# A change to a kernel

A Trainium2 kernel in raw Bass. Each change is traced through the code before it is run; then its result is given, and at the end why.

## The inputs

From the reference program:

~~~python
kernel_name = 'mk_seq_postln_d4_jaxref_r8_66d21c'
~~~

The reference program's inputs, by name, type and shape:

~~~text
L0_attn_tokens: float32 [8, 256, 128]
L0_attn_norm_w: float32 [128]
L0_attn_a: float32 [16, 64, 64]
L0_attn_b: float32 [16, 8, 64]
L0_attn_c: float32 [16, 64, 8]
L0_attn_skip: float32 [16, 8]
L0_attn_w_out: float32 [128, 128]
L0_attn_b_out: float32 [128]
L0_ffn_router_w: float32 [8, 128]
L0_ffn_w1: float32 [8, 128, 256]
L0_ffn_w2: float32 [8, 256, 128]
L1_attn_latent_queries: float32 [1, 64, 16, 8]
L1_attn_W_k: float32 [128, 128]
L1_attn_W_v: float32 [128, 128]
L1_attn_W_g: float32 [1024, 128]
L1_attn_W_p: float32 [128, 128]
L1_ffn_gate_w: float32 [64, 128]
L1_ffn_gate_bias: float32 [64]
L1_ffn_eg_w: float32 [64, 64, 128]
L1_ffn_eu_w: float32 [64, 64, 128]
L1_ffn_ed_w: float32 [64, 128, 64]
L1_ffn_sg_w: float32 [128, 128]
L1_ffn_su_w: float32 [128, 128]
L1_ffn_sd_w: float32 [128, 128]
L2_attn_Wq: float32 [128, 128]
L2_attn_Wk: float32 [128, 128]
L2_attn_Wv: float32 [128, 256]
L2_attn_Wg: float32 [128, 256]
L2_attn_Wgk: float32 [128, 4]
L2_attn_bgk: float32 [4]
L2_attn_Wo: float32 [256, 128]
L2_attn_gnorm_w: float32 [64]
L2_ffn_router_w: float32 [160, 128]
L2_ffn_expert_bias: float32 [160]
L2_ffn_w_gate: float32 [160, 64, 128]
L2_ffn_w_down: float32 [160, 128, 64]
L2_ffn_w_gate_shared: float32 [64, 128]
L2_ffn_w_down_shared: float32 [128, 64]
L3_attn_ln1_w: float32 [6, 128]
L3_attn_ln1_b: float32 [6, 128]
L3_attn_wq: float32 [6, 128, 128]
L3_attn_wk: float32 [6, 128, 128]
L3_attn_wv: float32 [6, 128, 128]
L3_attn_wo: float32 [6, 128, 128]
L3_attn_bo: float32 [6, 128]
L3_attn_ln2_w: float32 [6, 128]
L3_attn_ln2_b: float32 [6, 128]
L3_attn_w1: float32 [6, 128, 512]
L3_attn_w2: float32 [6, 512, 128]
L3_ffn_router_prob: float32 [4, 256, 4]
L3_ffn_norm_w: float32 [128]
L3_ffn_norm_b: float32 [128]
L3_ffn_q_w: float32 [128, 128]
L3_ffn_q_b: float32 [128]
L3_ffn_k_w: float32 [128, 128]
L3_ffn_k_b: float32 [128]
L3_ffn_v_w: float32 [128, 128]
L3_ffn_v_b: float32 [128]
L3_ffn_o_w: float32 [128, 128]
L3_ffn_o_b: float32 [128]
~~~

## The kernel

This version passes the check below. Parts that the changes do not touch are left out, as marked.

~~~python
from contextlib import ExitStack
import numpy as np
import concourse.bass as bass
from concourse import mybir
STAGES = '01234567'
F32 = mybir.dt.float32
BF16 = mybir.dt.bfloat16
F16 = mybir.dt.float16
ALU = mybir.AluOpType
ACT = mybir.ActivationFunctionType
AX = mybir.AxisListType
B, T, C = 8, 256, 128
N = B * T
P = 128
NT = N // P
NQ = 4
QW = N // NQ
LN_EPS = 1e-5
class Sems:
    def __init__(self, nc):
        self.nc, self.n, self.held = nc, 0, []
    def new(self, *names):
        out = []
        for name in names:
            guard = self.nc.semaphore(f"{name}_{self.n}")
            out.append(guard.__enter__())
            self.held.append((guard, out[-1]))
            self.n += 1
        return out if len(out) > 1 else out[0]
    def clear(self, first=0):
        nums = sorted(s.num for _, s in self.held[first:])
        run = 0
        for n in range(1, len(nums) + 1):
            if n == len(nums) or nums[n] != nums[n - 1] + 1:
                self.nc.gpsimd.sem_clear(range(nums[run], nums[n - 1] + 1))
                run = n
        self.nc.all_engine_barrier()
    def give_back(self):
        self.clear()
        for guard, _ in self.held:
            guard.__exit__(None, None, None)
# ... lines 42 to 48 stand in the diff
    G = NT // 4
    HT = NT // 2
    ps, ident = S.psum, S.ident
    with (nc.sbuf_tensor(f"ln_stat{S.sems.n}", [P, NT, 6], F32) as stats,
          nc.sbuf_tensor(f"ln_mv{S.sems.n}", [P, NT, 2], F32) as mv,
          nc.sbuf_tensor(f"ln_sd{S.sems.n}", [P, NT], F32) as std,
          nc.sbuf_tensor(f"ln_rs{S.sems.n}", [P, NT], F32) as rstd,
# ... lines 56 to 61 left out
        def _(pe):
            for g in range(G):
                for j in range(4):
                    i = 4 * g + j
                    last = nc.tensor.transpose(ps[:, g, j * C:(j + 1) * C], src[:, i * P:(i + 1) * P], ident[:])
                last.then_inc(rows_in, 1)
            if out is None:
                for g in range(G):
                    wait_normed(pe, g)
                    for j in range(4):
                        last = nc.tensor.transpose(ps[:, G + g, j * P:(j + 1) * P], rows[:, 4 * g + j, :], ident[:])
                    last.then_inc(back, 1)
# ... lines 74 to 117 left out
        def _(act):
            for h in range(2):
                half = slice(h * HT, (h + 1) * HT)
                act.wait_ge(aggr_s, h + 1)
                nc.scalar.activation(std[:, half], mv[:, half, 1], ACT.Sqrt, bias=S.eps_ap(eps)).then_inc(std_s, 1)
                g = 2 * h + 1
                act.wait_ge(shift_s, h + 1)
                for i in range(4 * g, 4 * g + 4):
# ... lines 126 to 133 stand in the diff
                    q = dst[:, g * QW:(g + 1) * QW]
                    if gain is None:
# ... lines 136 to 139 left out
        def _(engine):
            if pool is not None:
                pool(engine)
        @block.sync
        def _(sp):
            if sync is not None:
                sync(sp)
            if out is not None:
                rows_out = out.rearrange("b t c -> (b t) c").rearrange("(i p) c -> p i c", p=P)
                for g in range(G):
                    wait_normed(sp, g)
                    sp.dma_start(rows_out[:, 4 * g:4 * g + 4, :], rows[:, 4 * g:4 * g + 4, :]).then_inc(stored, 16)
                sp.wait_ge(stored, 16 * G)
def l0_attn(nc, S, A):
    NP, GP, K = 8, 4, 16
# ... lines 155 to 158 left out
    with ExitStack() as ctx:
        def sb(name, shape, dt=F32):
            return ctx.enter_context(nc.sbuf_tensor(name, shape, dt))
        rows = sb("rn_rows", [P, NT, C])
# ... lines 163 to 167 left out
        cols = sb("rn_cols", [P, 3])
# ... lines 169 to 184 left out
        block = ctx.enter_context(nc.Block(no_gpsimd_drain=True))
        at_hi, at_lo, c_hi, c_lo = [w_parts[:, n] for n in range(4)]
# ... lines 187 to 192 stand in the diff
            "rms_raw_up", "rms_base", "rms_sq", "rms_std", "rms_rstd", "rms_scaled", "rms_rows_up")
        xhi_s, xn_s, xlo_s, at_s, athi_s, atlo_s, bhi_s, b_s_done, chi_s, c_done = S.sems.new(
# ... lines 195 to 217 left out
        def _(sp):
# ... lines 219 to 231 left out
            for g in range(4):
# ... lines 233 to 237 left out
                            .then_inc(xs_got[g], 16)
# ... lines 239 to 244 stand in the diff
            pool.wait_ge(b_got, 16)
            nc.gpsimd.tensor_copy(b_s[:], b_w[:]).then_inc(bhi_s, 1)
            pool.wait_ge(bhi_s, 1)
            nc.gpsimd.tensor_tensor(b_s[32:64], b_w[32:64], b_s[32:64], ALU.subtract).then_inc(b_s_done, 1)
            pool.wait_ge(b_s_done, 1)
            pool.wait_ge(c_got, 16)
            nc.gpsimd.tensor_copy(c_hi, c_w[:]).then_inc(chi_s, 1)
            pool.wait_ge(chi_s, 1)
            nc.gpsimd.tensor_tensor(c_lo, c_w[:], c_hi, ALU.subtract).then_inc(c_done, 1)
# ... lines 254 to 416 left out
class Router:
    def __init__(self, nc, S, ctx, tag, E, EX, rows, w_router, top_k, score, weigh, bias=None, groups=None):
        def sb(name, shape, dt=F32):
            return ctx.enter_context(nc.sbuf_tensor(f"{tag}_{name}", shape, dt))
        self.nc, self.S, self.E, self.EX, self.rows, self.w_router, self.top_k = nc, S, E, EX, rows, w_router, top_k
# ... lines 422 to 436 stand in the diff
    def turned(self, n):
        h, c, q = self.turns[n]
# ... lines 439 to 451 stand in the diff
            if i % 2:
                last.then_inc(self.logits, 1)
        pe.wait_ge(self.score_s, NT // 2)
# ... lines 455 to 467 left out
        nc, ps, E = self.nc, self.S.psum, self.E
        halves = self.halves
# ... lines 470 to 496 left out
    def vector(self, dve):
        nc, ps, E, top_k = self.nc, self.S.psum, self.E, self.top_k
        sc, raw, comb = self.sc, self.raw, self.comb
        count = [0]
        def step(ins):
            count[0] += 1
            ins.then_inc(self.step_s, 1)
            dve.wait_ge(self.step_s, count[0])
        def choose(h, values, width, k, taken, into):
# ... lines 506 to 513 left out
            for i in tiles:
                last = nc.vector.match_replace(into[:, i, :], want[:, i, :], values[:, i, :], taken)
# ... lines 516 to 524 stand in the diff
                    last = nc.vector.tensor_tensor(raw[:, 2 * b:2 * b + 2, :],
                                                   ps[:, b, 0:2 * E].rearrange("p (i e) -> p i e", e=E),
                                                   self.bias_sb[:].unsqueeze(1).broadcast_to([P, 2, E]), ALU.add)\
                        .then_inc(self.score_s, 1)
                dve.wait_ge(self.score_s, 4 * h + 4)
# ... lines 530 to 536 stand in the diff
                step(nc.vector.tensor_tensor(self.gmask[:, half, :], self.replaced[:, half, 0:8], self.gsc[:, half, 0:8],
# ... lines 538 to 570 left out
        weights(1)
        for n in range(0, len(self.turns), 2):
# ... lines 573 to 579 stand in the diff
    NB = 3 if gated else 4
    ON_POOL = () if gated else ()
    ON_DVE = tuple(n for n in range(NQ) if n not in ON_POOL)
    ps = S.psum
    acc = [ps[:, n, :] for n in range(NQ)]
    gate_done, up_done, act_done, hu_done, hw_done, hi_done, lo_dve, lo_pool, down_done, split_hi, split_done, \
        split_start = S.sems.new(*(f"{tag}_{n}" for n in ("gate", "up", "act", "hu", "hw", "hi", "lo_dve", "lo_pool", "down",
# ... lines 587 to 592 stand in the diff
    comb = sb("comb", [P, UB, N], F32)
    stage = sb("stage", [P, UB, COLS], F32)
    w_hi, w_lo = sb("whi", [P, UB, COLS], F16), sb("wlo", [P, UB, COLS], F16)
# ... lines 596 to 616 left out
    def wait_low(engine, at, k):
        s, n = k // NQ, k % NQ
        lo, own = (lo_pool, ON_POOL) if n in ON_POOL else (lo_dve, ON_DVE)
        engine.wait_ge(lo, at(s, len(own), own.index(n) + 1))
# ... lines 621 to 633 stand in the diff
            with sp.Fori(0, U // UB - 1) as j:
                for s in range(UB):
                    sp.wait_ge(split_done, j * UB + (s + 1))
# ... lines 637 to 641 left out
        def _(pool):
# ... lines 643 to 648 left out
            def body(at, turn, first):
                for s in range(UB):
# ... lines 651 to 656 left out
                    nc.gpsimd.tensor_tensor(w_lo[:, s, :], stage[:, s, :], w_hi[:, s, :], ALU.subtract)\
                        .then_inc(split_done, 1)
                    for n in ON_POOL:
                        if not first or s > 0:
                            low(at, NQ * (s - 1) + n)
# ... lines 662 to 667 stand in the diff
            def product(out, cols, s, n):
                cut = slice(n * QW, (n + 1) * QW)
# ... lines 670 to 725 left out
        def _(dve):
# ... lines 727 to 731 left out
            def body(at, turn, first):
                for k in range(NQ * UB):
# ... lines 734 to 745 left out
                    if (n - 1) % NQ in ON_DVE and (not first or k >= 1):
                        low(at, k - 1)
# ... lines 748 to 766 stand in the diff
# ... lines 767 to 779 left out
def split_on(dve, sem, count, hi, lo, full):
    nc = dve.bass
    nc.vector.tensor_copy(hi, full).then_inc(sem, 1)
    dve.wait_ge(sem, count)
    return nc.vector.tensor_tensor(lo, full, hi, ALU.subtract)
def products(nc, out, lhs, rhs, first=True, last=True, skip=False):
# ... lines 786 to 789 left out
def l1_attn(nc, S, A):
    H, L, D, CH = 16, 64, 8, 128
    NCH = T // CH
    NP = H // 2
    VW = 2 * D + 2
# ... lines 795 to 807 stand in the diff
          nc.sbuf_tensor("la_athi", [P, B, NP, VW], F16) as at_hi,
          nc.sbuf_tensor("la_atlo", [P, B, NP, VW], F16) as at_lo,
          nc.sbuf_tensor("la_wT", [P, N], F32) as wT):
        def cols(a, n=P):
            return w_hi[:, a:a + n], w_lo[:, a:a + n]
# ... lines 813 to 833 stand in the diff
                        last = products(nc, ps[:, 2 * half + n, :], wk, (seen[0][:, cut], seen[1][:, cut]))
                    last.then_inc(k_up, 1)
                for b in range(B):
                    if b >= 4:
                        pe.wait_ge(done_s, b - 3)
                    for n in range(NCH):
                        last = products(nc, ps[n * L:(n + 1) * L, 4 + b % 4, 0:P], (seen[0][:, b, n], seen[1][:, b, n]),
                                        W_V)
                    last.then_inc(v_up, 1)
            @block.scalar
            def _(act):
                for b in range(B):
                    act.wait_ge(v_up, b + 1)
                    for n in range(NCH):
                        r = slice(n * L, (n + 1) * L)
                        last = nc.scalar.activation(v_hi[r, b, :, n, 0:2 * D],
                                                    ps[r, 4 + b % 4, 0:P].rearrange("p (c d) -> p c d", c=NP), ACT.Copy)
                    last.then_inc(v_high, 1)
            @block.vector
            def _(dve):
                for n in range(NCH):
                    r, other = slice(n * L, (n + 1) * L), slice((1 - n) * L, (2 - n) * L)
                    nc.vector.memset(v_hi[other, :, :, n, :], 0.0)
# ... lines 857 to 864 stand in the diff
                    for m, t in enumerate((kc, kr)):
# ... lines 866 to 885 left out
        s_up, mx_s, sub_s, exp_s, t_up, t_hi, t_lo, o_up, at_s, small = S.sems.new(
            *(f"lb_{n}" for n in ("s_up", "max", "sub", "exp", "t_up", "t_hi", "t_lo", "o_up", "at", "small")))
# ... lines 888 to 930 left out
            def _(act):
                def step(j, k):
                    if live(j, k - 1, B):
                        wait(act, t_up, j, k)
                        wait(act, o_up, j, k - 2)
                        nc.scalar.activation(pt_hi[:, (k - 1) % 2, :], turned, ACT.Copy).then_inc(t_hi, 1)
                    if live(j, k, B):
                        wait(act, sub_s, j, k + 1)
                        wait(act, t_up, j, k - 1)
                        nc.scalar.activation(e[:, k % 2, :], z[:, k % 2, :], ACT.Exp, scale=SC).then_inc(exp_s, 1)
                pipeline(act, B, 1, step)
# ... lines 942 to 981 left out
        g_up, mx_s, sub_s, exp_s, t_up, t_hi, t_lo, o_up, rec_s, row_s, w_up, w_out = S.sems.new(
            *(f"lc_{n}" for n in ("g_up", "max", "sub", "exp", "t_up", "t_hi", "t_lo", "o_up", "rec", "row", "w_up",
                                  "w_out")))
# ... lines 985 to 1024 left out
            def _(act):
                def step(j, k):
                    if live(j, k - 1, NT):
                        wait(act, t_up, j, k)
                        wait(act, o_up, j, k - 2)
                        nc.scalar.activation(et_hi[:, (k - 1) % 2, :], turned, ACT.Copy).then_inc(t_hi, 1)
                    if live(j, k, NT):
                        wait(act, sub_s, j, k + 1)
                        wait(act, t_up, j, k - 1)
                        nc.scalar.activation(e[:, k % 2, :], z[:, k % 2, :], ACT.Exp, scale=SC).then_inc(exp_s, 1)
                    if live(j, k - 3, NT):
                        wait(act, w_up, j, k - 2)
                        nc.scalar.activation(wT[:, bass.ds(j * (2 * P) + (k - 3) * P, P)], ps[:, 7, 0:P], ACT.Copy)\
                            .then_inc(w_out, 1)
                pipeline(act, NT, 3, step)
# ... lines 1040 to 1073 left out
            def _(dve):
                split_on(dve, wp_s, 1, wt_hi[:], wt_lo[:], wT[:]).then_inc(wp_s, 1)
                for n in range(NQ):
                    cut = slice(n * QW, (n + 1) * QW)
                    dve.wait_ge(y_up, n + 1)
                    nc.vector.tensor_tensor(S.rT[:, cut], S.xT[:, cut], ps[:, n, :], ALU.add)
            @block.tensor
            def _(pe):
                pe.wait_ge(wp_s, 2)
                for n in range(NQ):
                    cut = slice(n * QW, (n + 1) * QW)
                    products(nc, ps[:, n, :], W_P, (wt_hi[:, cut], wt_lo[:, cut])).then_inc(y_up, 1)
def l2_attn(nc, S, A):
    H, DK, DV = 4, 32, 64
    HV = H * DV
    TB = T // P
    PAIRS = 3 * P
    ps = S.psum
    WN = 2 * P + 2 * HV + H
    with ExitStack() as ctx:
        def sb(name, shape, dt):
            return ctx.enter_context(nc.sbuf_tensor(name, shape, dt))
        q_hi = sb("lg_qhi", [P, H, N], F16)
        q_lo = sb("lg_qlo", [P, H, N], F16)
        k_hi = sb("lg_khi", [P, N], F16)
# ... lines 1099 to 1104 left out
        ms = sb("lg_ms", [P, NT, H], F32)
# ... lines 1106 to 1125 stand in the diff
              nc.Block(no_gpsimd_drain=True) as block):
# ... lines 1127 to 1145 stand in the diff
                    products(nc, ps[:, 4 + n, :], W_K, x).then_inc(qk_up, 1)
# ... lines 1147 to 1166 left out
            def _(act):
# ... lines 1168 to 1175 left out
                for i in range(NT):
# ... lines 1177 to 1179 left out
                    nc.scalar.activation(gate[:, i, :], ps[:, a + 1, 0:HV], ACT.Silu).then_inc(v_high, 1)
                act.wait_ge(z_s, 1)
                nc.scalar.activation(e[:], za[:], ACT.Exp).then_inc(e_s, 1)
                act.wait_ge(e_s, 1)
# ... lines 1184 to 1191 stand in the diff
                for n in range(NQ):
                    cut = slice(n * QW, (n + 1) * QW)
                    dve.wait_ge(qk_hi, n + 1)
# ... lines 1195 to 1219 left out
        gs_up, sc_up, dec_s, exp_s, at_s, hi_s, lo_s, o_up, sq_s, og_s = S.sems.new(
            *(f"lh_{n}" for n in ("gs_up", "sc_up", "dec", "exp", "at", "hi", "lo", "o_up", "sq", "og")))
        U = 2 * H
# ... lines 1223 to 1321 left out
            def _(act):
                nc.scalar.activation(sd[:], ms[:], ACT.Sqrt, bias=S.eps_ap(1e-5), scale=1.0 / DV).then_inc(sd_s, 1)
                for n in range(NQ):
                    act.wait_ge(t_up, n + 1)
                    nc.scalar.activation(on_hi[:, n], ps[:, 2 * (n % 2):2 * (n % 2) + 2, :], ACT.Copy).then_inc(t_hi, 1)
# ... lines 1327 to 1362 left out
def l3_attn(nc, S, A):
# ... lines 1364 to 1370 stand in the diff
    ps = S.psum
# ... lines 1372 to 1380 stand in the diff
        rows, ke, v, kr, qt = (sb(f"lj_{n}", [P, N]) for n in ("rows", "ke", "v", "kr", "qt"))
# ... lines 1382 to 1385 left out
        block = ctx.enter_context(nc.Block(no_gpsimd_drain=True))
        y, x_hi, x_lo, xT = S.rT, S.x_hi, S.x_lo, S.xT
        in_rows, in_stats, in_aggr, in_log, in_rstd, in_normed, in_back, in_y, in_hi, in_lo = [
            S.sems.new(f"la_{n}", f"lb_{n}") for n in ("rows", "stats", "aggr", "log", "rstd", "normed", "back", "y", "hi", "lo")]
        in_shift = S.sems.new("la_shift")
        k_up, q_up, k_max, q_max, q_sub, k_exp, q_exp, v_up, kt_up, v_on, kt_on, q_sum, q_rec, q_on = S.sems.new(
            *(f"lk_{n}" for n in ("k_up", "q_up", "k_max", "q_max", "q_sub", "k_exp", "q_exp", "v_up", "kt_up", "v_on",
                                  "kt_on", "q_sum", "q_rec", "q_on")))
        c_up, c_on, qt_up, qt_on, w_up, k_recs, w_on, y_up, x_att = S.sems.new(
# ... lines 1395 to 1402 stand in the diff
        def turns():
# ... lines 1404 to 1422 left out
        STEP = dict(aT=0, ast=1, ars=2, ash=3, anm=4, abk=5, ay=6, alo=6, K=8, Q=8, kmax=8, qmax=8, qsub=9,
# ... lines 1424 to 1427 left out
                    split=(26, 29, 32))
# ... lines 1429 to 1457 stand in the diff
                    s, m = at
# ... lines 1459 to 1473 left out
                if layer == DEPTH - 1 and step == STEP["both"]:
                    pool.wait_ge(x_att, nth(layer, g))
# ... lines 1476 to 1481 stand in the diff
                top, low = home(g)
# ... lines 1483 to 1500 left out
                    last.then_inc(in_back[s], 1)
# ... lines 1502 to 1515 stand in the diff
                if step == STEP["Q"]:
# ... lines 1517 to 1557 left out
                if step == STEP["mix"]:
                    pe.wait_ge(in_lo[1], nth(layer, g))
                    pe.wait_ge(mix_low, layer + 1)
                    products(nc, top, (mix_hi[:], mix_lo[:]), x, last=False, skip=True)
                for k in range(FF):
# ... lines 1563 to 1575 stand in the diff
                            last.then_inc(down, 1)
# ... lines 1577 to 1583 stand in the diff
                at = norm_at(layer, step, "rs")
# ... lines 1585 to 1633 left out
                for k in range(FF):
                    if step == STEP[f"r{k}"]:
                        act.wait_ge(up[k], nth(layer, g))
# ... lines 1637 to 1643 stand in the diff
                at = norm_at(layer, step, "st")
# ... lines 1645 to 1713 left out
def l3_ffn(nc, S, A):
    H, DH, E = 8, 16, 4
    HG, QT = H // 4, T // E
    TB = T // P
# ... lines 1718 to 1733 stand in the diff
# ... lines 1734 to 1738 left out
# ... lines 1739 to 1767 stand in the diff
            S.sems.new(*(f"lq_{n}" for n in (
                "q_up", "k_up", "v_up", "q_hi", "k_hi", "q_lo", "k_lo", "v_on", "s_up", "max", "neg_hi", "neg", "neg_up",
                "neg_on", "t_up", "exp")))
        u_up, u_on, sums_up, logs_s, rec_s, o_s, o_hi_s, o_lo_s, y_up, y_on = S.sems.new(*(f"lq_{n}" for n in (
            "u_up", "u_on", "sums_up", "logs", "rec", "o", "o_hi", "o_lo", "y_up", "y_on")))
        block = ctx.enter_context(nc.Block(no_gpsimd_drain=True))
# ... lines 1774 to 1994 left out
def build(nc, A, out):
    S = State()
    S.sems = Sems(nc)
    S.eps = [1e-5, 1e-4, 1.0]
    with (nc.psum_tensor("ps", [P, 8, 512], F32) as ps,
          nc.sbuf_tensor("xT", [P, N], F32) as xT,
          nc.sbuf_tensor("rT", [P, N], F32) as rT,
          nc.sbuf_tensor("x_hi", [P, N], F16) as x_hi,
# ... lines 2003 to 2015 stand in the diff
            if k != STAGES[-1]:
                S.sems.give_back()
def layout(I):
    bf16 = mybir.dt.np(BF16)
    L = {}
# ... lines 2021 to 2055 left out
    L["m2_w"] = np.concatenate([ups(eg), downs(ed)], axis=2)
# ... lines 2057 to 2072 left out
    L["la_mask"] = np.tile(np.where(seen, 0.0, -1e30), (1, 8)).astype(bf16)
# ... lines 2074 to 2082 left out
    L["lg_norm"] = np.tile(I["L2_attn_gnorm_w"], 2)[:, None]
# ... lines 2084 to 2086 left out
    later = np.where(upto > 0, 0.0, -1e30).astype(bf16)
# ... lines 2088 to 2098 left out
    def first(w, n, both=False):
# ... lines 2100 to 2120 left out
def kernel(**inputs):
    import concourse.bacc as _bacc
    from concourse.bass_utils import run_bass_kernel_spmd as _run
    I = {k: np.asarray(v) for k, v in inputs.items()}
    L = layout(I)
    nc = _bacc.Bacc("TRN2", target_bir_lowering=False, num_devices=1)
    arrays, A = {}, {}
# ... lines 2128 to 2130 left out
        A[name] = nc.dram_tensor(f"in_{name}", a.shape, mybir.dt.from_np(a.dtype), kind="ExternalInput").ap()
    for name, rows in (("m0_shares", 8), ("m1_shares", 64), ("m2_shares", 160)):
        A[name] = nc.dram_tensor(name, (rows, N), F32).ap()
# ... lines 2134 to 2137 left out
~~~

## The check

Each version is built for the chip and then run in the instruction-level simulator with its race detector on. The run must end, and the outputs must be finite and agree with the reference within bounds. A version can fail by a data race, a semaphore race, a deadlock, NaN or inf, wrong values, a read of memory that it has not written, or a refusal by the build. The simulator fills memory that was never written with NaN and refuses most reads of bytes that still belong to an earlier tile.

## Change 1, to the kernel above

~~~diff
--- before.py
+++ after.py
@@ -42,7 +42,7 @@
         self.held = []
 class State:
     pass
-def layernorm_phase(nc, S, src, dst, eps=LN_EPS, gain=None, shift=None, out=None, sync=None, pool=None, ready=None):
+def layernorm_phase(nc, S, src, dst, eps=LN_EPS, gain=None, shift=None, out=None, sync=None, pool=None):
     rows_in, stats_s, aggr_s, std_s, rstd_s, shift_s, normed_dve, normed_act, back, stored, turned, high_s = S.sems.new(
         "ln_rows_in", "ln_stats", "ln_aggr", "ln_std", "ln_rstd", "ln_shift", "ln_normed_dve", "ln_normed_act",
         "ln_back", "ln_stored", "ln_turned", "ln_high")
@@ -126,8 +126,6 @@
                     last = nc.scalar.activation(rows[:, i, :], ps[:, g, i % 4 * C:(i % 4 + 1) * C], ACT.Identity,
                                                 bias=shifts[:, i:i + 1], scale=rstd[:, i:i + 1])
                 last.then_inc(normed_act, 1)
-            if ready is not None:
-                act.wait_ge(*ready)
             if out is None:
                 for g in range(G):
                     act.wait_ge(back, g + 1)
@@ -187,6 +185,8 @@
         norm_w, skip, b_out = cols[:, 0:1], cols[:, 1:2], cols[:, 2:3]
         id_got, idb_got, a_got, b_got, c_got, o_got = S.sems.new(
             "load_ident", "load_identb", "rnn_a_got", "rnn_b_got", "rnn_c_got", "rnn_o_got")
+        kept_got = S.sems.new("kept_got")
+        kept = [name for name in S.kept if not name.endswith(("_hi", "_lo"))]
         rows_got = [S.sems.new(f"load_rows{g}") for g in range(4)]
         xs_got = [S.sems.new(f"rnn_xs_got{g}") for g in range(4)]
         raw_up, base_s, sq_s, std_s, rstd_s, xr_s, rows_s = S.sems.new(
@@ -239,6 +239,9 @@
                 sp.wait_ge(xlo_s, g + 1)
                 for q in range(4):
                     sp.dma_start(xs_v[64:96, q, :, cut], lo_v[32 * q:32 * q + 32, :, cut]).then_inc(xs_got[g], 16)
+            for name in kept:
+                sp.dma_start(S.kept[name][:], A[name]).then_inc(kept_got, 16)
+            sp.wait_ge(kept_got, 16 * len(kept))
             sp.wait_ge(idb_got, 16)
         @block.gpsimd
         def _(pool):
@@ -422,15 +425,15 @@
         self.score, self.weigh, self.bias, self.groups = score, weigh, bias, groups
         self.chunks = [slice(c, min(c + P, EX)) for c in range(0, EX, P)]
         self.turns = [(h, c, q) for h in range(2) for c in range(len(self.chunks)) for q in range(2)]
-        self.wr, self.bias_sb = sb("w", [P, E]), sb("bias", [P, E])
+        self.wr, self.bias_sb = w_router, bias
         self.sc, self.raw, self.replaced = sb("sc", [P, NT, E + 8]), sb("raw", [P, NT, E]), sb("rep", [P, NT, E + 8])
         self.top, self.want = sb("top", [P, NT, 8]), sb("want", [P, NT, 8])
         self.gsc, self.gmask = sb("gsc", [P, NT, 16]), sb("gmask", [P, NT, 8])
         self.total, self.rec = sb("sum", [P, NT]), sb("rec", [P, NT])
         self.comb, self.combT = sb("comb", [P, NT, EX]), sb("combT", [P, len(self.chunks), N])
-        self.got, self.logits, self.score_s, self.step_s, self.biased, self.exp_s, self.weighed, self.scaled, \
+        self.logits, self.score_s, self.step_s, self.biased, self.exp_s, self.weighed, self.scaled, \
             self.comb_up, out_dve, out_act, self.stored = S.sems.new(
-                *(f"{tag}_{n}" for n in ("got", "logits", "score", "step", "biased", "exp", "weighed", "scaled",
+                *(f"{tag}_{n}" for n in ("logits", "score", "step", "biased", "exp", "weighed", "scaled",
                                          "comb_up", "comb_out_dve", "comb_out_act", "comb_stored")))
         self.comb_out = [out_dve, out_act]
         self.halves = [slice(0, NT // 2), slice(NT // 2, NT)]
@@ -439,13 +442,8 @@
         rows = self.chunks[c].stop - self.chunks[c].start
         at = (2 * h + q) * QW
         return self.combT[0:rows, c, at:at + QW], self.S.psum[0:rows, 4 + n % 4, :], self.rows[self.chunks[c], at:at + QW]
-    def sync(self, sp):
-        sp.dma_start(self.wr[:], self.w_router).then_inc(self.got, 16)
-        if self.bias is not None:
-            sp.dma_start(self.bias_sb[:], self.bias).then_inc(self.got, 16)
     def tensor(self, pe, seed):
         nc, ps, E = self.nc, self.S.psum, self.E
-        pe.wait_ge(self.got, 16 if self.bias is None else 32)
         for i in range(NT):
             last = nc.tensor.matmul(ps[:, i // 2, (i % 2) * E:(i % 2 + 1) * E], self.S.xT[:, i * P:(i + 1) * P],
                                     self.wr[:], start=True, stop=True)
@@ -516,9 +514,6 @@
             step(last)
         def scores(h):
             half = self.halves[h]
-            wide = self.bias_sb[:].unsqueeze(1).broadcast_to([P, NT // 2, E])
-            if self.bias is not None:
-                dve.wait_ge(self.got, 32)
             if self.score == "bias_sigmoid":
                 for b in range(4 * h, 4 * h + 4):
                     dve.wait_ge(self.logits, b + 1)
@@ -530,7 +525,8 @@
                 nc.vector.tensor_copy(self.total[:, half], raw[:, half, 0]).then_inc(self.biased, 1)
             elif self.score == "sigmoid_bias":
                 dve.wait_ge(self.score_s, 4 * h + 4)
-                step(nc.vector.tensor_tensor(raw[:, half, :], raw[:, half, :], wide, ALU.add))
+                step(nc.vector.tensor_tensor(raw[:, half, :], raw[:, half, :],
+                                             self.bias_sb[:].unsqueeze(1).broadcast_to([P, NT // 2, E]), ALU.add))
                 by_group = raw[:, half, :].rearrange("p i (g e) -> p i g e", g=8)
                 step(nc.vector.tensor_reduce(self.gsc[:, half, 0:8], by_group, AX.X, ALU.max))
                 choose(h, self.gsc, 8, self.groups, TAKEN, self.replaced[:, :, 0:16])
@@ -573,7 +569,7 @@
             out, turned, _ = self.turned(n)
             dve.wait_ge(self.comb_up, n + 1)
             nc.vector.tensor_copy(out, turned).then_inc(self.comb_out[0], 1)
-def experts_phase(nc, S, ctx, tag, weights, halves, func, gated, UB, route):
+def experts_phase(nc, S, ctx, tag, weights, halves, func, gated, UB, route, later=(), loads=()):
     U, _, COLS = weights.shape
     LAG = NQ
     HB = 2 * UB
@@ -587,6 +583,7 @@
                                                           "split_hi", "split", "split_start")))
     slot_got = [S.sems.new(f"{tag}_slot{s}") for s in range(UB)]
     comb_got = [S.sems.new(f"{tag}_comb_got{s}") for s in range(UB)]
+    loaded = S.sems.new(f"{tag}_loaded")
     x_hi, x_lo = S.x_hi, S.x_lo
     def sb(name, shape, dt):
         return ctx.enter_context(nc.sbuf_tensor(f"{tag}_{name}", shape, dt))
@@ -621,13 +618,14 @@
     with nc.Block(no_gpsimd_drain=True) as block:
         @block.sync
         def _(sp):
-            route.sync(sp)
             def spread(row, s):
                 many = 2 if halves else 1
                 sp.dma_start(comb[:, s, :], route.rows[bass.ds(row, many)].unsqueeze(0)
                              .broadcast_to([P // many, many, N])).then_inc(comb_got[s], 16)
             for s in range(UB):
                 sp.dma_start(stage[:, s, :], weights[s]).then_inc(slot_got[s], 16)
+            for dst, src in loads:
+                sp.dma_start(dst, src).then_inc(loaded, 16)
             sp.wait_ge(route.stored, 16 * len(route.turns))
             for s in range(1 if halves else 0, UB):
                 spread(2 * (s - 1) if halves else s // 2, s)
@@ -662,6 +660,14 @@
             each_body(pool, body)
             for n in ON_POOL:
                 low(fixed, NQ * (U - 1) + n)
+            if loads:
+                pool.wait_ge(loaded, 16 * len(loads))
+            for n, (full, hi, lo) in enumerate(later):
+                nc.gpsimd.tensor_copy(hi, full).then_inc(split_hi, 1)
+                pool.wait_ge(split_hi, U + n + 1)
+                nc.gpsimd.tensor_tensor(lo, full, hi, ALU.subtract).then_inc(split_done, 1)
+            if later:
+                pool.wait_ge(split_done, U + len(later))
         @block.tensor
         def _(pe):
             route.tensor(pe, open_sums)
@@ -748,19 +754,23 @@
             each_body(dve, body)
             if NQ - 1 in ON_DVE:
                 low(fixed, NQ * U - 1)
-def moe(nc, S, tag, E, weights, rows, halves, func, gated, UB, **routing):
+def moe(nc, S, tag, E, weights, rows, halves, func, gated, UB, later=(), loads=(), **routing):
     with ExitStack() as ctx:
         route = Router(nc, S, ctx, f"{tag}r", E, rows.shape[0], rows, **routing)
-        experts_phase(nc, S, ctx, tag, weights, halves, func, gated, UB, route)
+        experts_phase(nc, S, ctx, tag, weights, halves, func, gated, UB, route, later, loads)
 def l0_ffn(nc, S, A):
     moe(nc, S, "m0", 8, A["m0_w"], A["m0_shares"], False, ACT.Gelu, False, 4,
-        w_router=A["m0_router"], top_k=2, score="logits", weigh="softmax")
+        later=[tuple(S.kept[name + part][:] for part in ("_w", "_hi", "_lo")) for name in ("la", "lg")],
+        w_router=S.kept["m0_router"], top_k=2, score="logits", weigh="softmax")
 def l1_ffn(nc, S, A):
     moe(nc, S, "m1", 64, A["m1_w"], A["m1_shares"], True, ACT.Silu, True, 3,
-        w_router=A["m1_router"], top_k=6, score="sigmoid_bias", weigh=(1e-8, 1.0), bias=A["m1_bias"], groups=4)
+        w_router=S.kept["m1_router"], top_k=6, score="sigmoid_bias", weigh=(1e-8, 1.0), bias=S.kept["m1_bias"], groups=4)
 def l2_ffn(nc, S, A):
-    moe(nc, S, "m2", 160, A["m2_w"], A["m2_shares"], True, ACT.Silu, False, 3,
-        w_router=A["m2_router"], top_k=8, score="bias_sigmoid", weigh=(1e-9, 2.5), bias=A["m2_bias"])
+    first = [S.kept[name][:, 0, 0:12 * P] for name in ("lj_w", "lj_whi", "lj_wlo")]
+    loads = [(S.kept["lj_w"][:, 0, :], A["lj_w"][0])]
+    loads += [(S.kept[name][:], A[name]) for name in ("lj_cols", "lj_own", "lq_w", "lq_cols", "lq_vb", "lq_sel")]
+    moe(nc, S, "m2", 160, A["m2_w"], A["m2_shares"], True, ACT.Silu, False, 3, later=[first], loads=loads,
+        w_router=S.kept["m2_router"], top_k=8, score="bias_sigmoid", weigh=(1e-9, 2.5), bias=S.kept["m2_bias"])
 def pipeline(eng, n, lag, step, unroll=2, head=None):
     head = head or max(4, unroll)
     for k in range(head):
@@ -795,13 +805,8 @@
     SC = D ** -0.5
     ps = S.psum
     WN = 4 * P + H * L + NP * P
-    with (nc.sbuf_tensor("la_w", [P, WN], F32) as w,
-          nc.sbuf_tensor("la_whi", [P, WN], F16) as w_hi,
-          nc.sbuf_tensor("la_wlo", [P, WN], F16) as w_lo,
-          nc.sbuf_tensor("la_rope", [P, 2, NCH * L], F32) as rope,
-          nc.sbuf_tensor("la_mask", [P, 512], BF16) as mask,
-          nc.sbuf_tensor("la_own", [P, 2 * D], F32) as own,
-          nc.sbuf_tensor("la_khi", [P, B, NCH, L], F16) as k_hi,
+    w_hi, w_lo, rope, mask, own = (S.kept["la_" + n] for n in ("hi", "lo", "rope", "mask", "own"))
+    with (nc.sbuf_tensor("la_khi", [P, B, NCH, L], F16) as k_hi,
           nc.sbuf_tensor("la_klo", [P, B, NCH, L], F16) as k_lo,
           nc.sbuf_tensor("la_vhi", [P, B, NP, NCH, VW], F16) as v_hi,
           nc.sbuf_tensor("la_vlo", [P, B, NP, NCH, VW], F16) as v_lo,
@@ -813,21 +818,19 @@
         W_K, W_KR, W_V, W_P = (cols(n * P) for n in range(4))
         W_G = [cols(4 * P + n * 512, 512) for n in range(2)]
         Q = [cols(4 * P + H * L + n * P) for n in range(NP)]
-        got, parts_s, k_up, v_up, v_high, rope_s, done_s = S.sems.new(
-            "la_got", "la_parts", "la_kup", "la_vup", "la_vhigh", "la_rope", "la_kv")
+        got, k_up, v_up, v_high, rope_s, done_s = S.sems.new(
+            "la_got", "la_kup", "la_vup", "la_vhigh", "la_rope", "la_kv")
         with (nc.sbuf_tensor("la_kc", [P, 2, 512], F32) as kc,
               nc.sbuf_tensor("la_kr", [P, 2, 512], F32) as kr,
               nc.Block(no_gpsimd_drain=True) as block):
             seen = [x[:].rearrange("p (b n c) -> p b n c", b=B, n=NCH)[:, :, :, 0:L] for x in (S.x_hi, S.x_lo)]
             @block.sync
             def _(sp):
-                for dst, src in ((w[:], "la_w"), (rope[:], "la_rope"), (mask[:], "la_mask"), (own[:], "la_own"),
-                                 (at_hi[:], "la_ones_hi"), (at_lo[:], "la_zeros")):
+                for dst, src in ((at_hi[:], "la_ones_hi"), (at_lo[:], "la_zeros")):
                     sp.dma_start(dst, A[src]).then_inc(got, 16)
-                sp.wait_ge(got, 96)
+                sp.wait_ge(got, 32)
             @block.tensor
             def _(pe):
-                pe.wait_ge(parts_s, 2)
                 for half in range(2):
                     cut = slice(4 * half, 4 * half + 4)
                     for n, wk in enumerate((W_K, W_KR)):
@@ -857,8 +860,6 @@
                     nc.vector.memset(v_lo[other, :, :, n, :], 0.0)
                     nc.vector.memset(v_hi[r, :, :, n, 2 * D:VW], 1.0)
                     nc.vector.memset(v_lo[r, :, :, n, 2 * D:VW], 0.0)
-                dve.wait_ge(got, 96)
-                split_on(dve, parts_s, 1, w_hi[:], w_lo[:], w[:]).then_inc(parts_s, 1)
                 n = 0
                 for half in range(2):
                     dve.wait_ge(k_up, half + 1)
@@ -1106,20 +1107,13 @@
         g_hi = sb("lg_ghi", [P, B, TB, H], F16)
         g_lo = sb("lg_glo", [P, B, TB, H], F16)
         G = sb("lg_G", [P, TB, B, H], F32)
-        wo = sb("lg_wo", [P, 2, P], F32)
         wo_hi = sb("lg_wohi", [P, 2, P], F16)
         wo_lo = sb("lg_wolo", [P, 2, P], F16)
-        norm_w = sb("lg_norm", [P, 1], F32)
-        tri = sb("lg_tri", [P, 2 * PAIRS], F16)
-        mask = sb("lg_mask", [P, PAIRS], BF16)
-        got, zero_s, parts_s, qk_up, qk_hi, qk_lo, v_up, v_high, v_done, z_s, e_s, log_s, cum_s = S.sems.new(
-            *(f"lg_{n}" for n in ("got", "zero", "parts", "qk_up", "qk_hi", "qk_lo", "v_up", "v_high", "v_done", "z",
+        w_hi, w_lo, bgk, wo, norm_w, tri, mask = (S.kept["lg_" + n] for n in ("hi", "lo", "bgk", "wo", "norm", "tri", "mask"))
+        zero_s, qk_up, qk_hi, qk_lo, v_up, v_high, v_done, z_s, e_s, log_s, cum_s = S.sems.new(
+            *(f"lg_{n}" for n in ("zero", "qk_up", "qk_hi", "qk_lo", "v_up", "v_high", "v_done", "z",
                                   "e", "log", "cum")))
-        with (nc.sbuf_tensor("lg_w", [P, WN], F32) as w,
-              nc.sbuf_tensor("lg_whi", [P, WN], F16) as w_hi,
-              nc.sbuf_tensor("lg_wlo", [P, WN], F16) as w_lo,
-              nc.sbuf_tensor("lg_bgk", [P, H], F32) as bgk,
-              nc.sbuf_tensor("lg_z", [P, NT, H], F32) as z,
+        with (nc.sbuf_tensor("lg_z", [P, NT, H], F32) as z,
               nc.sbuf_tensor("lg_abs", [P, NT, H], F32) as za,
               nc.sbuf_tensor("lg_e", [P, NT, H], F32) as e,
               nc.sbuf_tensor("lg_l", [P, NT, H], F32) as lg,
@@ -1127,19 +1121,12 @@
             def cols(a, n):
                 return w_hi[:, a:a + n], w_lo[:, a:a + n]
             W_Q, W_K, W_V, W_G = cols(0, P), cols(P, P), cols(2 * P, HV + H), cols(2 * P + HV + H, HV)
-            @block.sync
-            def _(sp):
-                for dst, src in ((w[:], "lg_w"), (bgk[:], "lg_bgk"), (wo[:], "lg_wo"), (norm_w[:], "lg_norm"),
-                                 (tri[:], "lg_tri"), (mask[:], "lg_mask")):
-                    sp.dma_start(dst, A[src]).then_inc(got, 16)
-                sp.wait_ge(got, 96)
             @block.gpsimd
             def _(pool):
                 nc.gpsimd.memset(q_hi[:].rearrange("p h n -> p (h n)").bitcast(F32), 0.0).then_inc(zero_s, 1)
                 nc.gpsimd.memset(q_lo[:].rearrange("p h n -> p (h n)").bitcast(F32), 0.0).then_inc(zero_s, 1)
             @block.tensor
             def _(pe):
-                pe.wait_ge(parts_s, 2)
                 for n in range(NQ):
                     x = [t[:, n * QW:(n + 1) * QW] for t in (S.x_hi, S.x_lo)]
                     products(nc, ps[:, n, :], W_Q, x)
@@ -1184,8 +1171,6 @@
                 nc.scalar.activation(lg[:], e[:], ACT.Ln, bias=S.one).then_inc(e_s, 1)
             @block.vector
             def _(dve):
-                dve.wait_ge(got, 96)
-                split_on(dve, parts_s, 1, w_hi[:], w_lo[:], w[:]).then_inc(parts_s, 1)
                 nc.vector.tensor_scalar(wo[:], wo[:], norm_w[:, 0:1], None, ALU.mult).then_inc(log_s, 1)
                 dve.wait_ge(log_s, 1)
                 split_on(dve, log_s, 2, wo_hi[:], wo_lo[:], wo[:])
@@ -1364,7 +1349,6 @@
     DEPTH = A["lj_w"].shape[0]
     H, DH, FF = 8, 16, 4
     HG = 4 * H
-    WN = (4 + 3 * FF) * P
     LENGTH = 36
     SKEW = (0, 2, 10, 5)
     FIRST = tuple(sorted(range(NQ), key=lambda g: (SKEW[g], g)))
@@ -1372,9 +1356,9 @@
     with ExitStack() as ctx:
         def sb(name, shape, dt=F32):
             return ctx.enter_context(nc.sbuf_tensor(name, shape, dt))
-        x0, cols, own = sb("lj_x0", [P, N]), sb("lj_cols", [P, DEPTH, 5]), sb("lj_own", [P, P])
-        w = sb("lj_w", [P, 2, WN])
-        w_hi, w_lo = sb("lj_whi", [P, 2, 12 * P], F16), sb("lj_wlo", [P, 2, 12 * P], F16)
+        x0 = sb("lj_x0", [P, N])
+        w, w_hi, w_lo, cols, own = (S.kept["lj_" + n] for n in ("w", "whi", "wlo", "cols", "own"))
+        ahead = [S.kept["lq_" + n] for n in ("w", "whi", "wlo")]
         mix, mix_hi, mix_lo = sb("lj_mix", [P, P]), sb("lj_mixhi", [P, P], F16), sb("lj_mixlo", [P, P], F16)
         stats, mv = sb("lj_stat", [P, NT, 6]), sb("lj_mv", [P, NT, 2])
         logv, rstd, shift = sb("lj_logv", [P, NT]), sb("lj_rstd", [P, NT]), sb("lj_shift", [P, NT])
@@ -1395,8 +1379,9 @@
             *(f"ll_{n}" for n in ("c_up", "c_on", "qt_up", "qt_on", "w_up", "k_rec", "w_on", "y_up", "x_att")))
         up, h_high, h_low = [[S.sems.new(f"lm_{n}{k}") for k in range(FF)] for n in ("up", "high", "low")]
         down, x_ffn, x_both = S.sems.new("lm_down", "lm_x", "lm_x_both")
-        got, w_got0, w_got1, w_high, w_split, mix_up, mix_on, mix_high, mix_low = S.sems.new(
-            *(f"lw_{n}" for n in ("got", "got0", "got1", "high", "split", "mix_up", "mix_on", "mix_high", "mix_low")))
+        w_got0, w_got1, w_high, w_split, mix_up, mix_on, mix_high, mix_low = S.sems.new(
+            *(f"lw_{n}" for n in ("got0", "got1", "high", "split", "mix_up", "mix_on", "mix_high", "mix_low")))
+        ahead_high, ahead_low = S.sems.new("lq_w_high", "lq_w_low")
         w_got = (w_got0, w_got1)
         def nth(layer, g):
             return 4 * layer + FIRST.index(g) + 1
@@ -1429,29 +1414,32 @@
         LAST = FIRST[-1]
         @block.sync
         def _(sp):
-            sp.dma_start(w[:, 0, :], A["lj_w"][0]).then_inc(w_got[0], 16)
-            sp.dma_start(cols[:], A["lj_cols"]).then_inc(got, 16)
-            sp.dma_start(own[:], A["lj_own"]).then_inc(got, 16)
             for layer in range(1, DEPTH):
                 if layer >= 2:
                     sp.wait_ge(w_up, nth(layer - 2, LAST))
                     sp.wait_ge(mix_up, layer - 1)
-                    sp.wait_ge(w_split, 3 * (layer - 1))
+                    if layer >= 3:
+                        sp.wait_ge(w_split, 3 * (layer - 2))
                 sp.dma_start(w[:, layer % 2, :], A["lj_w"][layer]).then_inc(w_got[layer % 2], 16)
         @block.gpsimd
         def _(pool):
             def split(layer, n):
                 run = slice(4 * n * P, 4 * (n + 1) * P)
                 if n == 0:
-                    pool.wait_ge(w_got[layer % 2], 16 * (layer // 2 + 1))
+                    pool.wait_ge(w_got[layer % 2], 16 * ((layer + 1) // 2))
                     if layer >= 2:
                         pool.wait_ge(down, nth(layer - 2, LAST))
                 nc.gpsimd.tensor_copy(w_hi[:, layer % 2, run], w[:, layer % 2, run]).then_inc(w_high, 1)
-                pool.wait_ge(w_high, 3 * layer + n + 1)
+                pool.wait_ge(w_high, 3 * (layer - 1) + n + 1)
                 nc.gpsimd.tensor_tensor(w_lo[:, layer % 2, run], w[:, layer % 2, run], w_hi[:, layer % 2, run],
                                         ALU.subtract).then_inc(w_split, 1)
-            for n in range(3):
-                split(0, n)
+            def split_ahead(n):
+                run = slice(4 * n * P, min(4 * (n + 1), 25) * P)
+                nc.gpsimd.tensor_copy(ahead[1][:, run], ahead[0][:, run]).then_inc(ahead_high, 1)
+                pool.wait_ge(ahead_high, n + 1)
+                nc.gpsimd.tensor_tensor(ahead[2][:, run], ahead[0][:, run], ahead[1][:, run], ALU.subtract)\
+                    .then_inc(ahead_low, 1)
+            piece_n = 0
             for g, layer, step in turns():
                 at = norm_at(layer, step, "lo")
                 if at and 0 <= at[1] - at[0] < DEPTH:
@@ -1476,6 +1464,10 @@
                     nc.gpsimd.tensor_tensor(x0[:, cut(g)], xT[:, cut(g)], x0[:, cut(g)], ALU.add).then_inc(x_both, 1)
                 if layer + 1 < DEPTH and g == LAST and step in STEP["split"]:
                     split(layer + 1, STEP["split"].index(step))
+                if layer == DEPTH - 1 and step in STEP["split"][0:2] and piece_n < 7:
+                    split_ahead(piece_n)
+                    piece_n += 1
+            pool.wait_ge(ahead_low, 7)
         @block.tensor
         def _(pe):
             for g, layer, step in turns():
@@ -1502,14 +1494,16 @@
                 if not 0 <= layer < DEPTH:
                     continue
                 if g == 0 and step == STEP["mixup"]:
-                    pe.wait_ge(w_got[layer % 2], 16 * (layer // 2 + 1))
+                    if layer > 0:
+                        pe.wait_ge(w_got[layer % 2], 16 * ((layer + 1) // 2))
                     for f in range(FF):
                         last = nc.tensor.matmul(top[:, 0:P], whole(layer, 4 + 2 * FF + f), whole(layer, 4 + FF + f),
                                                 start=(f == 0), stop=(f == FF - 1))
                     last.then_inc(mix_up, 1)
                 if step == STEP["K"]:
                     pe.wait_ge(in_lo[0], nth(layer, g))
-                    pe.wait_ge(w_split, 3 * layer + 1)
+                    if layer > 0:
+                        pe.wait_ge(w_split, 3 * (layer - 1) + 1)
                     if g == 0:
                         pe.wait_ge(mix_on, layer + 1)
                     products(nc, top, piece(layer, 1), x).then_inc(k_up, 1)
@@ -1563,13 +1557,15 @@
                     if step == STEP[f"u{k}"]:
                         if k == 0:
                             pe.wait_ge(in_lo[1], nth(layer, g))
-                            pe.wait_ge(w_split, 3 * layer + 2)
+                            if layer > 0:
+                                pe.wait_ge(w_split, 3 * (layer - 1) + 2)
                         else:
                             pe.wait_ge(h_low[k - 1], nth(layer, g))
                         products(nc, low, piece(layer, 4 + k), x).then_inc(up[k], 1)
                     if step == STEP[f"d{k}"]:
                         pe.wait_ge(h_low[k], nth(layer, g))
-                        pe.wait_ge(w_split, 3 * layer + 3)
+                        if layer > 0:
+                            pe.wait_ge(w_split, 3 * (layer - 1) + 3)
                         last = products(nc, top, piece(layer, 4 + FF + k), (h_hi[:, g, k, :], h_lo[:, g, k, :]),
                                         first=False, last=(k == FF - 1), skip=True)
                         if k == FF - 1:
@@ -1577,7 +1573,6 @@
         @block.scalar
         def _(act):
             nc.scalar.preload_act_table_set("natural_log_exp_and_others")
-            act.wait_ge(got, 32)
             for g, layer, step in turns():
                 top, low = home(g)
                 tiles = cut(g, 4)
@@ -1637,7 +1632,6 @@
                         nc.scalar.activation(h_hi[:, g, k, :], low, ACT.Relu).then_inc(h_high[k], 1)
         @block.vector
         def _(dve):
-            dve.wait_ge(got, 32)
             for g, layer, step in turns():
                 top, low = home(g)
                 tiles, pair = cut(g, 4), cut(g, 2)
@@ -1718,16 +1712,12 @@
     W32 = 32
     SC = C ** -0.5
     ps = S.psum
-    WT = (2 * HG + 1) * E + 5
-    WN = WT * P
     QUADS = B * HG
     PAIRS = 2 * QUADS
     with ExitStack() as ctx:
         def sb(name, shape, dt=F32):
             return ctx.enter_context(nc.sbuf_tensor(name, shape, dt))
-        w = sb("lq_w", [P, WN])
-        w_hi, w_lo = sb("lq_whi", [P, WN], F16), sb("lq_wlo", [P, WN], F16)
-        cols, v_b, sel = sb("lq_cols", [P, 2 + 2 * HG + E]), sb("lq_vb", [P, P]), sb("lq_sel", [P, P])
+        w_hi, w_lo, cols, v_b, sel = (S.kept["lq_" + n] for n in ("whi", "wlo", "cols", "vb", "sel"))
         ones = sb("lq_ones", [P, P], BF16)
         x2 = sb("lq_x2", [P, N])
         q_hi, q_lo, k_hi, k_lo = (sb(f"lq_{n}", [P, 2, HG, 2 * T], F16) for n in ("qhi", "qlo", "khi", "klo"))
@@ -1739,29 +1729,19 @@
         u_sb = sb("lq_u", [P, 2, HG, T])
         logs, rec, o = sb("lq_logs", [P, HG * T]), sb("lq_rec", [P, HG * T]), sb("lq_o", [P, HG * T])
         o_hi, o_lo = sb("lq_ohi", [P, HG * T], F16), sb("lq_olo", [P, HG * T], F16)
-        cols_got, w_got, rest_got, w_hi_s, w_lo_s = S.sems.new("lq_cols_got", "lq_w_got", "lq_rest_got", "lq_w_hi", "lq_w_lo")
-        def load(sp):
-            sp.dma_start(cols[:], A["lq_cols"]).then_inc(cols_got, 16)
-            sp.dma_start(w[:], A["lq_w"]).then_inc(w_got, 16)
-            sp.dma_start(v_b[:], A["lq_vb"]).then_inc(rest_got, 16)
-            sp.dma_start(sel[:], A["lq_sel"]).then_inc(rest_got, 16)
-            sp.wait_ge(rest_got, 32)
-        def split(pool):
-            nc.gpsimd.memset(v[:], 0.0)
+        cleared = S.sems.new("lq_cleared")
+        def clear(pool):
+            nc.gpsimd.memset(v[:], 0.0).then_inc(cleared, 1)
             nc.gpsimd.memset(ones[:], 1.0)
             nc.gpsimd.memset(neg_parts[:], 0.0)
-            pool.wait_ge(cols_got, 16)
             for n in range(E):
                 c = 2 + 2 * HG + n
                 quarter = [t[:].rearrange("p (b n t) -> p n b t", b=B, n=E)[:, n] for t in (x2, S.xT)]
                 nc.gpsimd.tensor_scalar(quarter[0], quarter[1], 2.0, cols[:, c:c + 1], ALU.mult, ALU.add)
-            pool.wait_ge(w_got, 16)
-            nc.gpsimd.tensor_copy(w_hi[:], w[:]).then_inc(w_hi_s, 1)
-            pool.wait_ge(w_hi_s, 1)
-            nc.gpsimd.tensor_tensor(w_lo[:], w[:], w_hi[:], ALU.subtract).then_inc(w_lo_s, 1)
-            nc.gpsimd.memset(v[:, :, :, :, DH:DH + 1], 1.0)
-            pool.wait_ge(w_lo_s, 1)
-        layernorm_phase(nc, S, S.xT, S.rT, gain=cols[:, 0:1], shift=cols[:, 1:2], sync=load, pool=split, ready=(cols_got, 16))
+            pool.wait_ge(cleared, 1)
+            nc.gpsimd.memset(v[:, :, :, :, DH:DH + 1], 1.0).then_inc(cleared, 1)
+            pool.wait_ge(cleared, 2)
+        layernorm_phase(nc, S, S.xT, S.rT, gain=cols[:, 0:1], shift=cols[:, 1:2], pool=clear)
         def weight(n):
             return w_hi[:, n * P:(n + 1) * P], w_lo[:, n * P:(n + 1) * P]
         q_up, k_up, v_up, q_hi_s, k_hi_s, q_lo_s, k_lo_s, v_s, s_up, max_s, neg_hi_s, neg_s, neg_up, neg_on, t_up, exp_s = \
@@ -2003,13 +1983,31 @@
           nc.sbuf_tensor("x_lo", [P, N], F16) as x_lo,
           nc.sbuf_tensor("ident", [P, P], F32) as ident,
           nc.sbuf_tensor("identb", [P, P], BF16) as identb,
-          nc.sbuf_tensor("epsilons", [P, 3], F32) as epsilons):
+          nc.sbuf_tensor("epsilons", [P, 3], F32) as epsilons,
+          nc.sbuf_tensor("kept_m2_router", [P, 160], F32) as m2_router,
+          nc.sbuf_tensor("kept_m2_bias", [P, 160], F32) as m2_bias,
+          ExitStack() as early, ExitStack() as late):
+        S.kept = {"m2_router": m2_router, "m2_bias": m2_bias}
+        def keep(stack, *tiles):
+            for name, shape, dt in tiles:
+                S.kept[name] = stack.enter_context(nc.sbuf_tensor("kept_" + name, shape, dt))
+        keep(early, ("m0_router", [P, 8], F32), ("m1_router", [P, 64], F32), ("m1_bias", [P, 64], F32),
+             ("la_hi", [P, 2560], F16), ("la_lo", [P, 2560], F16), ("la_w", [P, 2560], F32), ("la_rope", [P, 2, P], F32),
+             ("la_mask", [P, 512], BF16), ("la_own", [P, 16], F32), ("lg_hi", [P, 772], F16), ("lg_lo", [P, 772], F16),
+             ("lg_w", [P, 772], F32), ("lg_bgk", [P, 4], F32), ("lg_wo", [P, 2, P], F32), ("lg_norm", [P, 1], F32),
+             ("lg_tri", [P, 768], F16), ("lg_mask", [P, 384], BF16))
         S.psum, S.xT, S.rT, S.ident, S.identb, S.epsilons = ps, xT, rT, ident, identb, epsilons
         S.x_hi, S.x_lo = x_hi, x_lo
         S.eps_ap = lambda e: epsilons[:, S.eps.index(e):S.eps.index(e) + 1]
         S.one = S.eps_ap(1.0)
         stages = [l0_attn, l0_ffn, l1_attn, l1_ffn, l2_attn, l2_ffn, l3_attn, l3_ffn]
         for k in STAGES:
+            if k == "5":
+                early.close()
+                keep(late, ("lj_w", [P, 2, 16 * P], F32), ("lj_whi", [P, 2, 12 * P], F16), ("lj_wlo", [P, 2, 12 * P], F16),
+                     ("lj_cols", [P, 6, 5], F32), ("lj_own", [P, P], F32), ("lq_w", [P, 25 * P], F32),
+                     ("lq_whi", [P, 25 * P], F16), ("lq_wlo", [P, 25 * P], F16), ("lq_cols", [P, 10], F32),
+                     ("lq_vb", [P, P], F32), ("lq_sel", [P, P], F32))
             stages[int(k)](nc, S, A)
             if k not in "56":
                 layernorm_phase(nc, S, rT, xT, out=out if k == STAGES[-1] else None)
~~~

### Trace

1. The hunks, in order:
   - `layernorm_phase` loses `ready` and its ACT wait.
   - `l0_attn` gains `kept_got`, the list `kept`, and SP loads of kept tiles.
   - `Router` loses its `got` semaphore, its two tiles, `sync`, and the waits in PE and DVE; `wr` and `bias_sb` become kept tiles.
   - `experts_phase` gains `later`, `loads`, `loaded`, SP DMAs, and a Pool tail on `split_hi` and `split_done`. `moe` passes them on; `l0_ffn` gives `later`, `l2_ffn` both.
   - `l1_attn` and `l2_attn` drop weight tiles, loads, `parts_s` and splits.
   - `l3_attn` drops layer 0's load and split, renumbers `w_got`, `w_high` and `w_split`, and adds `split_ahead`.
   - `l3_ffn` drops its load and weight split and keeps the clears.
   - `build` adds kept tiles, in stacks `early` and `late`.

2. Names and shapes in `kept`. At stage 0 `S.kept` holds the two m2 tiles and 17 early ones; `endswith(("_hi", "_lo"))` removes la_hi, la_lo, lg_hi and lg_lo, leaving 15. The wait is 16 * 15 = 240, and every name is a former DMA source. Shapes against the old constants:
   - la: 4*128 + 16*64 + 8*128 = 2560; rope 2 x 128; own 16.
   - lg: 256 + 512 + 4 = 772; tri 768; mask 384.
   - routers 8, 64, 160.
   - lj_w: 16P. lq: (2*2+1)*4+5 = 25 blocks, cols 2+4+4 = 10.

   All agree. DEPTH comes from a left-out array; the kept 6 assumes it.

3. Is each former wait replaced? `Router.tensor` used `pe.wait_ge(self.got, ...)`; its tiles now land before `sp.wait_ge(kept_got, 16 * len(kept))` lets SP leave the l0 block, and `give_back` runs `all_engine_barrier()` before stage 1. The unpack names 11 semaphores and the list gives 11. With `bias=None` in m0, `bias_sb` is None, but only the "bias_sigmoid" and "sigmoid_bias" arms touch it, and m0 scores by "logits".

4. Pool tail in m0. The weights have U units; `split_done` rises once per unit by the printed line. The tail copies la with `split_hi`, waits U+1, subtracts, then lg with U+2, and ends with `split_done >= U + 2`. If the left-out copy raises `split_hi` once per unit, these are exact; that line is left out. Could the extra `split_done` increments meet an earlier wait falsely? They come only after all U unit increments, when every unit wait is already met. Operands are SBUF only, which suits GpSimd. The copy-to-subtract dependence has a wait, as the Trainium skill's GPSIMD page wants where cores differ, and here the partitions stay with their core anyway.

5. Does the tail finish before l1 reads la_hi? The blocks use `no_gpsimd_drain=True`, so an unwaited Pool write could outlive the block. `pool.wait_ge(split_done, U + len(later))` holds Pool until the last subtract is complete.

6. m2 tail. `loads` is lj_w[0] plus six names, 7 DMAs; SP issues them before its `route.stored` wait, and Pool waits 112 before splitting `lj_w[:, 0, 0:12P]`. The full 112 means all seven landed, since no partial count is used. The order (full, hi, lo) matches the names.

7. Is early storage free when late reuses it? `early.close()` comes at k == "5", after stage 4's layernorm and barrier. m0/m1 routers, la and lg are last used in stages 1 to 4; m2 tiles sit outside `early`.

8. l1. PE begins without `parts_s`, and ACT may write `v_hi` while DVE is still clearing it. For n = 0, ACT writes rows 0:64, columns 0:2D; DVE clears rows 64:128 and sets rows 0:64 to 1.0 from column 2D on. For n = 1 the halves swap. The bytes are disjoint. `got` is now 2 DMAs, 32, waited by SP; `at_hi` has no reader in the printed lines of this block.

9. l2. `wo` is scaled in place after its load in stage 0; the `log_s` wait stays before `split_on`. PE reads kept lg_hi and lg_lo, closed by step 5. The semaphores are 11 against 11 names.

10. l3_attn counts.
    - Layer 1 loads slot 1: 16*((1+1)//2) = 16. Layer 2 is the first load of slot 0: 16*(3//2) = 16. Layer 3: 32; layer 4: 32; layer 5: 48.
    - `w_high` for layer 1 runs 1, 2, 3, layer 2 runs 4, 5, 6; `w_split` likewise. PE at layer 2 waits 4, 5, 6.
    - SP before layer 3 waits `w_split >= 3`, which is layer 1's split of slot 1. Before layer 2 no split wait is needed, since layer 0's split ended in stage 5; `w_up` and `mix_up >= 1` still guard the FP32 readers.

11. `split_ahead`. In layer 5 steps 26 and 29 for four groups give up to 8 visits; seven pieces run, n = 6 covering block 24. Would `ahead_low >= 7` hang? `turns` is left out, but the pipeline runs each group through the 36 steps of a layer, and 29 lies below later work. No piece waits on another engine. The final wait also covers block exit.

12. l3_ffn clear. The first memset of `v` raises `cleared` to 1; the ones column waits for it and raises it to 2. `ones`, `neg_parts` and `x2` are earlier in Pool's queue; each core takes its shares in order, so the last memset's completion covers them. The removed `ready` guarded `cols`, now loaded in stage 5.

13. Space. Persistent tiles: 8192*2 + 4096*2 + 512 + 256 + 12 + 1280 = 26636 bytes. Late: 16384 + 12288 + 120 + 512 + 12800 + 12800 + 40 + 1024 = 55968. Early is about 32660. m2's router adds about 61056, `comb` 24576; some of the remaining expert tiles are left out, so no total can be formed. That is the weakest point, together with left-out uses of removed names such as `w`.

14. Forecast: no printed line yields a fault. The riskiest new access is l3_attn's layer-0 read of kept lj_whi and lj_wlo without any wait; `pool.wait_ge(split_done, U + len(later))` and the stage barrier close it. Behind it stands SBUF space in m2, which printed lines do not refute. The version should pass.

Verdict before the run: it passes the check (chance of passing: 80 in 100).

### Result

The version passed the check. It also gave the right result on a Trainium2 chip.

## Why change 1 passed

A near version failed with a semaphore race:

~~~text
SemaphoreRace: Pool (I-23428) clears semaphore 110:lq_w_low_322 from 7 to 0 but is not ordered after these increments of it, which may then land after it:
  Pool (I-18118) (incremented it to 7)
~~~

From that version to this one:

~~~diff
--- before.py
+++ after.py
@@ -1468,4 +1468,5 @@
                     split_ahead(piece_n)
                     piece_n += 1
+            pool.wait_ge(ahead_low, 7)
         @block.tensor
         def _(pe):
@@ -1739,5 +1740,6 @@
                 nc.gpsimd.tensor_scalar(quarter[0], quarter[1], 2.0, cols[:, c:c + 1], ALU.mult, ALU.add)
             pool.wait_ge(cleared, 1)
-            nc.gpsimd.memset(v[:, :, :, :, DH:DH + 1], 1.0)
+            nc.gpsimd.memset(v[:, :, :, :, DH:DH + 1], 1.0).then_inc(cleared, 1)
+            pool.wait_ge(cleared, 2)
         layernorm_phase(nc, S, S.xT, S.rT, gain=cols[:, 0:1], shift=cols[:, 1:2], pool=clear)
         def weight(n):
~~~

The easiest break was the last piece of `split_ahead`: its subtract ends in `.then_inc(ahead_low, 1)`, and no other printed line waits on that semaphore. After the stage `give_back` runs `self.nc.gpsimd.sem_clear(...)` before `self.nc.all_engine_barrier()`, so the barrier cannot order the increment before the clear. Sharing the Pool queue does not order them either: the Trainium skill's PSUM page says sequencer-only semaphore operations wait only for earlier instructions to be dispatched, and its GPSIMD page says completion gates only what waits on the semaphore.

`pool.wait_ge(ahead_low, 7)` orders them. Seven pieces (25 blocks, four at a time) give seven increments, so Pool cannot reach the clear before the last one has landed. The near version lacked that line, and its message names exactly this: Pool (I-23428) clears `lq_w_low_322` from 7 to 0, unordered after Pool (I-18118), which incremented it to 7. The rule comes from the message. The same wait also completes the `lq_wlo` writes before Pool leaves the block. Whether a late increment would land on the chip is not run.

The trace in hindsight. The forecast was right. Step 11 came nearest: it says "The final wait also covers block exit", and step 5 gives the reason for the sister tail, an unwaited Pool write outliving the block. Neither traces the clear in `give_back`, which the near run shows to be what that wait protects, so the main risk is only partly closed. Step 4 rested on a left-out `split_hi` count, step 11 on left-out `turns`, step 2 on an assumed DEPTH of 6, and step 13 could form no space total. The pass settles those doubts: the build found room, the waits were met, and the results were right.

To carry over. When a change adds a semaphore that a Pool compute instruction increments, check that a wait that covers its final count, or an explicit drain, precedes the `sem_clear`, even when Pool itself issues the clear.
